# A change to a kernel

A Trainium2 kernel in raw Bass. Each change is traced through the code before it is run; then its result is given, and at the end why.

## The inputs

The reference program's inputs, by name, type and shape:

~~~text
x: float32 [1, 256, 512]
ctx_512: float32 [1, 4096, 128]
L0_xattn_Wq: float32 [2048, 512]
L0_xattn_w_kc_q: float32 [16, 128, 384]
L0_xattn_w_kc_kv: float32 [16, 128, 128]
L0_xattn_W_qr: float32 [16, 384, 64]
L0_xattn_W_kr: float32 [16, 128, 64]
L0_xattn_Wo: float32 [512, 2048]
L0_attn_Wqa: float32 [512, 128]
L0_attn_Wqb: float32 [128, 1536]
L0_attn_Wkva: float32 [512, 192]
L0_attn_Wkvb: float32 [128, 1024]
L0_attn_Wo: float32 [512, 512]
L0_ffn_router_w: float32 [32, 512]
L0_ffn_e_bias: float32 [32]
L0_ffn_W_gate: float32 [32, 512, 256]
L0_ffn_W_up: float32 [32, 512, 256]
L0_ffn_W_down: float32 [32, 256, 512]
L0_ffn_shared_gate: float32 [512, 512]
L0_ffn_shared_up: float32 [512, 512]
L0_ffn_shared_down: float32 [512, 512]
~~~

## The kernel

This version passes the check below. Parts that the changes do not touch are left out, as marked.

~~~python
from contextlib import ExitStack
import numpy as np
import concourse.bass as bass
from concourse import mybir
F32 = mybir.dt.float32
BF16 = mybir.dt.bfloat16
ACT = mybir.ActivationFunctionType
ALU = mybir.AluOpType
AX = mybir.AxisListType
P = 128
T = 256
TT = T // P
D = 512
DC = D // P
L = 4096
LT = L // P
H = 16
NPAIR = H // 2
K = 128
CQ = 384
R = 64
GROUP = 4
SLOTS = 2 * LT // GROUP
HALF = SLOTS // 2
VW = 2 * K + 1
CW = K + 1
NH2 = 16
PE2, NOPE = 64, 32
QW = PE2 + NOPE
V2 = 32
E = 32
FI = 256
FC = FI // P
CAP = 10
SLOT = 32
GE = P // SLOT
NG = E // GE
W_GU = DC * 2 * FI
W_EXP = W_GU + FC * D
RING = 13
RING_LOW, RING_MID = 8, 11
TRIOS = (NG + 2) // 3
QK_BUFS, SM_BUFS = 4, 5
SH_EARLY = 3
XPW = E * CAP + SLOT - CAP
ROUTE_GROUPS, TOP_GROUPS, TOP_EXPERTS, ROUTE_SCALE = 8, 3, 4, 2.5
NEG = -3.0e38
FILL = 3.0e38
EPS = 1e-5
C_ID, C_MASK, C_EARLY, C_ONES, C_IOTA, C_COS, C_SIN = 0, 128, 512, 640, 768, 784, 1040
C_END = 1296
W_PAIR = DC * 2 * K + (CQ // P) * 2 * K + (CQ // P) * 2 * R
CHUNKS = L // 512
MAXIMA = CHUNKS * TT
def plan(first, after):
    keys = [(1, c, c if first else 2 * c - 4) for c in range(0 if first else 2, CHUNKS)]
    keys += [(2, c, SLOTS - 4 + c) for c in range(2)] if after else []
    at = [2, 3, 4, 4, 5, 6, 6, 7, 8, 8, 9, 10, 10, 11, 12, 13] if first else [None, None, *range(BIAS_SLOT)]
    maxima = [(1, m, slot) for m, slot in enumerate(at) if slot is not None]
    maxima += [(2, m, BIAS_SLOT + m) for m in range(2)] if after else []
    return [[[(d, n) for d, n, slot in what if slot == s] for what in (keys, maxima)] for s in range(SLOTS)]
BIAS_SLOT = SLOTS - 2
ENTRY, STEADY, LAST_BUT_ONE, LAST = plan(True, True), plan(False, True), plan(False, False), [[[], []]] * SLOTS
# ... lines 64 to 85 left out
ROPE_AFTER = 3 * (DC + 2) - 1
PER_ROPE = 7
PER_STEP = 2
BEFORE = before_loop()
PAIR_BUFS = 6
def expert(k):
    trio, r = k // GE // 3, k // GE % 3
    each = min(3, NG - 3 * trio)
    return 12 * trio + each * (k % GE) + r
def wait(eng, sem, value):
    if isinstance(value, int) and value <= 0:
        return
    eng.wait_ge(sem, value)
def wait_apart(eng, sem, value, passed):
    if not isinstance(value, int):
        eng.wait_ge(sem, value)
        eng.sem_inc(passed, 1)
    else:
        wait(eng, sem, value)
def layer(nc, a, out):
    with ExitStack() as ctx:
        def sb(name, shape, dt=F32):
            return ctx.enter_context(nc.sbuf_tensor(name, shape, dt))
        def ps(name, cols):
            return ctx.enter_context(nc.psum_tensor(name, [P, cols], F32))
        def sem(name):
            return ctx.enter_context(nc.semaphore(name))
        top = [0]
        arena = sb("arena", [P, 53200])
        def cut(cols, at=None):
            o = top[0] if at is None else at
            if at is None:
                top[0] += cols
            return arena[:, o:o + cols]
# ... lines 120 to 128 left out
        k2 = cut(L).bitcast(BF16).rearrange("p (j l) -> p j l", j=2)
        p_f = cut(2048).rearrange("p (b n) -> p b n", b=2)
        p_hi = cut(1024).bitcast(BF16).rearrange("p (b n) -> p b n", b=2)
        p_lo = cut(1024).bitcast(BF16).rearrange("p (b n) -> p b n", b=2)
        q_at = top[0]
        q1_all = cut(H * T // 2).bitcast(BF16).rearrange("p (h s) -> p h s", h=H)
# ... lines 135 to 225 left out
        b_mm, b_copied, qhk_mm, qhk_copied, q_mm, qhi_done, qlo_done = (
            sem(n) for n in ("b_mm", "b_copied", "qhk_mm", "qhk_copied", "q_mm", "qhi_done", "qlo_done"))
        s_scores, s_phi, s_pf, s_hi, s_pv, s_out = (
            sem(n) for n in ("s_scores", "s_phi", "s_pf", "s_hi", "s_pv", "s_out"))
        s_plo = [sem(n) for n in ("s_plo_even", "s_plo_odd")]
        s_kmm, s_khi, s_kfree, s_mmm, s_mfree = (sem(n) for n in ("s_kmm", "s_khi", "s_kfree", "s_mmm", "s_mfree"))
        s_mx, s_negm, s_tmm, s_bias, s_rsum = (sem(n) for n in ("s_mx", "s_negm", "s_tmm", "s_bias", "s_rsum"))
        k_copied = [[sem(f"k_copied{j}{half}") for half in range(2)] for j in range(2)]
        q_copied = [sem(f"q_copied{j}") for j in range(2)]
        qmax_copied, next_copied = sem("qmax_copied"), sem("next_copied")
        ctx_done = sem("ctx_done")
        ct_mm, ct_copied, lat_mm, lat_copied, o1_mm, x1_done = (
# ... lines 238 to 253 left out
        sh_mm, sh_silu, sh_done, gu_mm, gu_silu, hid_done, hT_mm, hT_copied, y_mm, y_copied, comb_mm, x3_done = (
            sem(n) for n in ("sh_mm", "sh_silu", "sh_done", "gu_mm", "gu_silu", "hid_done", "hT_mm", "hT_copied",
                             "y_mm", "y_copied", "comb_mm", "x3_done"))
        sp_passed, pool_passed = sem("sp_passed"), sem("pool_passed")
        block = ctx.enter_context(nc.Block())
        @block.sync
        def _(sp):
            sp.dma_start(x, a["x"].rearrange("a (s p) d -> p (a s) d", p=P)).then_inc(ld_x, 16)
            sp.dma_start(const, a["const"]).then_inc(ld_const, 16)
            def load_pair(n):
                if n >= PAIR_BUFS:
                    sp.wait_ge(b_mm, 2 * (n - PAIR_BUFS + 1))
                sp.dma_start(w_pair[:, n % PAIR_BUFS, :], a["w_pair"][n]).then_inc(ld_pair[n % PAIR_BUFS], 16)
            def load_context(n):
                t = slice(8 * n, 8 * n + 8)
                sp.dma_start(ctx_in[:, t, :], a["ctx"][:, t, :]).then_inc(ld_ctx[n], 16)
                sp.dma_start(rope[:, t], a["rope"][:, t]).then_inc(ld_ctx[n], 16)
# ... lines 271 to 280 left out
            def copy_keys(q):
                def keys_of(j, half):
                    src, c = slice(R * j, R * j + R), slice(L // 2 * half, L // 2 * (half + 1))
                    wait_apart(sp, s_kfree, q * CHUNKS + CHUNKS // 2 * (half + 1), sp_passed)
                    wait_apart(sp, s_scores, (q - 1) * SLOTS + HALF * j + HALF // 2 * (half + 1), sp_passed)
                    sp.dma_start(k1[0:R, j, c], k_hi[src, c]).then_inc(k_copied[j][half], 16)
                    sp.dma_start(k1[R:2 * R, j, c], k_lo[src, c]).then_inc(k_copied[j][half], 16)
                    sp.dma_start(k2[0:R, j, c], k_hi[src, c]).then_inc(k_copied[j][half], 16)
                def queries_of(j):
                    wait_apart(sp, s_scores, (q - 1) * SLOTS + HALF * (j + 1), sp_passed)
                    sp.dma_start(q1[:, j, :], q1_all[:, bass.ds(q * 2 + j, 1), :].rearrange("p a s -> p (a s)")).then_inc(q_copied[j], 16)
                    sp.dma_start(q2[0:R, j, :], q2_all[0:R, bass.ds(q * 2 + j, 1), :].rearrange("p a s -> p (a s)")).then_inc(q_copied[j], 16)
                keys_of(0, 0)
                queries_of(0)
                keys_of(1, 0)
                keys_of(0, 1)
                keys_of(1, 1)
                queries_of(1)
            sp.wait_ge(qhi_done, 2)
            sp.wait_ge(qlo_done, 2)
            copy_keys(0)
            sp.wait_ge(qhi_done, H)
            sp.wait_ge(qlo_done, H)
            sp.dma_start(w_a, a["w_a"]).then_inc(ld_wa, 16)
            sp.dma_start(w_router, a["w_router"]).then_inc(ld_router, 16)
            sp.dma_start(bias_e, a["e_bias"].partition_broadcast(P)).then_inc(ld_bias, 16)
            sp.dma_start(wkv, a["w_kv"]).then_inc(ld_wkv, 16)
            sp.dma_start(wo1, a["w_o1"]).then_inc(ld_wo1, 16)
            with sp.Fori(1, NPAIR) as q:
                copy_keys(q)
            sp.wait_ge(s_pv, NPAIR * SLOTS)
            sp.dma_start(w_qb, a["w_qb"]).then_inc(ld_qb, 16)
            sp.dma_start(w_kvb, a["w_kvb"]).then_inc(ld_kvb, 16)
            sp.wait_ge(ctx_done, H)
            sp.dma_start(wo2, a["w_o2"]).then_inc(ld_wo2, 16)
            def load_expert(k, part, done):
                sp.dma_start(ring[k % RING][:, part], a["w_exp"][expert(k)][:, part]).then_inc(done[k % RING], 16)
            gate_up, down = slice(0, W_GU), slice(W_GU, W_EXP)
            def load_whole(k):
                load_expert(k, gate_up, ld_gu)
                load_expert(k, down, ld_down)
            for k in range(RING_LOW):
                load_whole(k)
            sp.wait_ge(o1_mm, H + 1)
            for k in range(RING_LOW, RING_MID):
                load_whole(k)
            sp.wait_ge(q2_mm, NH2)
            sp.dma_start(sh_in, a["w_shared_in"].rearrange("p (i n c k) -> p i n c k", i=DC, n=2, c=DC)).then_inc(ld_shared[0], 16)
            sp.wait_ge(pT_mm, NH2)
            load_whole(RING_MID)
            sp.wait_ge(x2_mm, TT)
            sp.dma_start(sd, a["w_shared_out"].rearrange("p (c n) -> p c n", c=DC)).then_inc(ld_shared[1], 16)
            sp.wait_ge(sh_mm, SH_EARLY)
            load_whole(RING_MID + 1)
            for g in range((E - RING + GE - 1) // GE):
                new = range(RING + GE * g, min(RING + GE * (g + 1), E))
                sp.wait_ge(gu_mm, g + 1)
                for k in new:
                    load_expert(k, gate_up, ld_gu)
                sp.wait_ge(y_mm, g + 1)
                for k in new:
                    load_expert(k, down, ld_down)
            for s in range(TT):
                sp.wait_ge(x3_done, s + 1)
                sp.dma_start(out.rearrange("a (s p) d -> p (a s) d", p=P)[:, s, :], x[:, s, :]).then_inc(stored, 16)
            sp.wait_ge(stored, TT * 16)
        @block.gpsimd
        def _(pool):
            for n in range(4):
                pool.wait_ge(ld_ctx[n], 32)
                wait(pool, kr_done, n - 1)
                t = slice(8 * n, 8 * n + 8)
                for half in range(2):
                    sin = rope[:, t, 1, 32 * half:32 * half + 32].unsqueeze(3).to_broadcast([P, 8, 32, 2])
                    o = slice(64 * half, 64 * half + 64)
                    i = slice(64 - 64 * half, 128 - 64 * half)
                    nc.gpsimd.tensor_tensor(kr2[:, n % 2, :, o].rearrange("p t (i e) -> p t i e", e=2),
                                            ctx_in[:, t, i].rearrange("p t (i e) -> p t i e", e=2),
                                            sin, ALU.mult).then_inc(rot_done, 1)
            def bring(q):
                wait_apart(pool, s_mmm, q * MAXIMA, pool_passed)
                nc.gpsimd.tensor_copy(q_max, q1_all[:, bass.ds(q * 2, 2), :]).then_inc(qmax_copied, 1)
                nc.gpsimd.tensor_copy(wkr_now[:, 0, :], wkr_hi[:, bass.ds(q * P, P)]).then_inc(qmax_copied, 1)
                nc.gpsimd.tensor_copy(wkr_now[:, 1, :], wkr_lo[:, bass.ds(q * P, P)]).then_inc(qmax_copied, 1)
            def bring_next(q):
                if not (isinstance(q, int) and q == 2):
                    wait_apart(pool, s_mmm, (q - 1) * MAXIMA + 2, pool_passed)
                nc.gpsimd.tensor_copy(q_max_next, q1_all[:, bass.ds(q * 2, 2), :]).then_inc(next_copied, 1)
                nc.gpsimd.tensor_copy(wkr_next[:, 0, :], wkr_hi[:, bass.ds(q * P, P)]).then_inc(next_copied, 1)
                nc.gpsimd.tensor_copy(wkr_next[:, 1, :], wkr_lo[:, bass.ds(q * P, P)]).then_inc(next_copied, 1)
            def low_part(p, s):
                wait_apart(pool, s_pf, p * SLOTS + s + 1, pool_passed)
                wait_apart(pool, s_pv, p * SLOTS + s - 1, pool_passed)
                nc.gpsimd.tensor_tensor(p_lo[:, s % 2, :], p_f[:, s % 2, :], p_hi[:, s % 2, :], ALU.subtract).then_inc(s_plo[0], 1)
            pool.wait_ge(qhi_done, 2)
            pool.wait_ge(wkr_split, 2)
            bring(0)
            pool.wait_ge(kr_done, 4)
            pool.wait_ge(qmax_copied, 3)
            one2 = float(np.array([0x3F803F80], np.uint32).view(np.float32)[0])
            nc.gpsimd.memset(arena[R:R + 1, k2_at:k2_at + L], one2).then_inc(ones_done, 1)
            pool.wait_ge(ones_done, 1)
            def normalise(h):
                o = ctx_all[:, :, bass.ds(h, 1), :].rearrange("p s a d -> p (s a) d")
                wait_apart(pool, s_rsum, h + 1, pool_passed)
                nc.gpsimd.tensor_tensor(o, raw[:, :, 0:K], rsum.unsqueeze(2).to_broadcast([P, TT, K]), ALU.mult).then_inc(ctx_done, 1)
            pool.wait_ge(qhi_done, H)
            bring(1)
            def body(p, after=True):
                for s in range(0, SLOTS, 2):
                    if s == 0 and not (isinstance(p, int) and p == 0):
                        normalise(p * 2 - 1)
                    if s == HALF:
                        normalise(p * 2)
                    low_part(p, s)
                    if after and s == 4:
                        bring_next(p + 2)
                    if after and s == BIAS_SLOT - 2:
                        bring(p + 2)
            body(0)
            with pool.Fori(1, NPAIR - 2) as p:
                body(p)
            body(NPAIR - 2, after=False)
            body(NPAIR - 1, after=False)
            normalise(H - 1)
            for h in range(NH2):
                pool.wait_ge(q2_turned, 2 * h + 2)
                q = qk[0:PE2, h % QK_BUFS, 0:T]
                nc.gpsimd.tensor_tensor(q, q, rope_b[0:PE2, h % 2, :], ALU.add).then_inc(q2_done, 1)
            pool.wait_ge(pT_mm, NH2)
            pool.wait_ge(q2_done, NH2)
            nc.gpsimd.memset(ow, 0.0).then_inc(cleared, 1)
            pool.wait_ge(x2_mm, TT)
            nc.gpsimd.memset(xpT[:, :, E * CAP:XPW], 0.0).then_inc(cleared, 1)
            pool.wait_ge(xp_mm, DC)
            pool.wait_ge(ow_done, 2 * TT)
            nc.gpsimd.memset(hT, 0.0).then_inc(cleared, 1)
        @block.scalar
        def _(act):
            def std(n):
                m = mv.rearrange("p (s c) -> p s c", c=4)
                for s in range(TT):
                    act.wait_ge(ln_var, TT * (n - 1) + s + 1)
                    nc.scalar.activation(m[:, s, 2:3], m[:, s, 1:2], ACT.Sqrt).then_inc(ln_std, 1)
                for s in range(TT):
                    act.wait_ge(ln_tr, TT * (n - 1) + s + 1)
                    nc.scalar.copy(xnT[:, :, P * s:P * s + P], psE[s].rearrange("p (c s) -> p c s", c=DC)).then_inc(ln_T, 1)
            std(1)
            def rope_high(n):
                act.wait_ge(kr_done, n + 1)
                nc.scalar.copy(vx[:, 8 * n:8 * n + 8, 0:K], kr[:, n % 2]).then_inc(vhi_done, 1)
                act.wait_ge(krT_done, n + 1)
                nc.scalar.copy(kt_hi[:, 1024 * n:1024 * n + 1024], psS[0][:, :]).then_inc(kthi_done, 1)
                if n == 2:
                    act.wait_ge(ld_wkr, 16)
                    nc.scalar.copy(wkr_hi, wkr_in).then_inc(wkr_split, 1)
            def query(what, h):
                if what == "hk":
                    act.wait_ge(qhk_mm, h + 1)
                    wait(act, q_mm, h - 1)
                    nc.scalar.copy(qhk[:, h % 2, :], psO[h % 2][:, 0:T]).then_inc(qhk_copied, 1)
                elif what == "b":
                    act.wait_ge(b_mm, h + 1)
                    nc.scalar.copy(b_dup[:, h % 2, :].rearrange("p (a r) -> p a r", a=2),
                                   psF[h % 2][:, 0:R].unsqueeze(1).to_broadcast([P, 2, R])).then_inc(b_copied, 1)
                else:
                    act.wait_ge(q_mm, h + 1)
                    nc.scalar.copy(q1_all[:, h, :], psF[h % 2][:, T:2 * T]).then_inc(qhi_done, 1)
            def keys_high(q, c):
                act.wait_ge(s_kmm, q * CHUNKS + c + 1)
                if c % (CHUNKS // 2) == 0:
                    wait(act, k_copied[0][c // (CHUNKS // 2)], q * 48)
                    wait(act, k_copied[1][c // (CHUNKS // 2)], q * 48)
                bank = psE[c % 2] if isinstance(q, int) and q == 0 else psO[1]
                nc.scalar.copy(k_hi[:, 512 * c:512 * c + 512], bank[:, :]).then_inc(s_khi, 1)
            def body(p, todo):
                for s in range(SLOTS):
                    t = p * SLOTS + s
                    act.wait_ge(s_scores, t + 1)
                    wait(act, s_hi, t - 1)
                    wait(act, s_plo[s % 2], p * HALF + s // 2)
                    nc.scalar.activation(p_hi[:, s % 2, :], psS[s % 2][:, :], ACT.Exp).then_inc(s_phi, 1)
                    nc.scalar.activation(p_f[:, s % 2, :], psS[s % 2][:, :], ACT.Exp).then_inc(s_pf, 1)
                    for d, c in todo[s][0]:
                        keys_high(p + d, c)
            for what, n, *rest in BEFORE:
                if what == "rope":
                    rope_high(n)
                elif what == "k":
                    keys_high(0, n)
                elif what not in "mt" and (what != "hk" or rest[0] == DC - 1):
                    query(what, n)
            body(0, ENTRY)
            with act.Fori(1, NPAIR - 2) as p:
                body(p, STEADY)
            body(NPAIR - 2, LAST_BUT_ONE)
            body(NPAIR - 1, LAST)
            for h in range(H):
                act.wait_ge(ct_mm, h + 1)
                wait(act, lat_mm, h - 1)
                nc.scalar.copy(ctxT[:, h % 2, :], psS[0][:, 512 * (h % 2):512 * (h % 2) + T]).then_inc(ct_copied, 1)
            std(2)
            act.wait_ge(qa_mm, 1)
            nc.scalar.copy(qa, psA[0][:, 0:T]).then_inc(qa_copied, 1)
            act.wait_ge(qa_mm, 2)
            nc.scalar.copy(ckv, psA[1][:, 0:T]).then_inc(qa_copied, 1)
            def nope_part(h):
                act.wait_ge(nope_mm, h // 4 + 1)
                wait(act, s2_mm, h - QK_BUFS + 1)
                nc.scalar.copy(qk[PE2:QW, h % QK_BUFS, :], psA[1][NOPE * (h % 4):NOPE * (h % 4 + 1), :]).then_inc(qk_copied, 1)
                if h == 0:
                    for st in range(TT):
                        act.wait_ge(v_mm, st + 1)
                        nc.scalar.copy(v2[:, st, :], psF[st][:, :]).then_inc(v_copied, 1)
            def exps(h):
                m = sm[:, h % SM_BUFS, :]
                act.wait_ge(s2_max, h + 1)
                nc.scalar.activation(m[:, 0:P], m[:, 0:P], ACT.Exp, bias=negm2[:, h, 0:1],
                                     accum_out=sums2[:, 0, h:h + 1]).then_inc(s2_exp, 1)
                nc.scalar.activation(m[:, P:3 * P], m[:, P:3 * P], ACT.Exp, bias=negm2[:, h, 1:2],
                                     accum_out=sums2[:, 1, h:h + 1]).then_inc(s2_exp, 1)
            def weights_back(h):
                act.wait_ge(pT_mm, h + 1)
                wait(act, o2_mm, h - 1)
                nc.scalar.copy(pT[:, h % 2, :], psA[0][:, 0:3 * P]).then_inc(pT_copied, 1)
# ... lines 506 to 517 left out
            def group_silu(g):
                act.wait_ge(gu_mm, g + 1)
                wait(act, hT_mm, g - 1)
                nc.scalar.activation(hid[:, g % 2, :], psF[g % 2][:, 0:FI], ACT.Silu).then_inc(gu_silu, 1)
            def group_back(g):
                act.wait_ge(hT_mm, g + 1)
                if g == 0:
                    act.wait_ge(cleared, 3)
                wait(act, y_mm, g - 2)
                o = CAP * (g % 3)
                nc.scalar.copy(hT[:, g % 3].rearrange("p c (j n) -> p (c j) n", j=GE)[:, :, o:o + CAP],
                               psE[g % 2][:, 0:FI].rearrange("p (j n) -> p j n", n=SLOT)[:, :, 0:CAP]).then_inc(hT_copied, 1)
            def shared_silu(i):
                act.wait_ge(sh_mm, i + 1)
                nc.scalar.activation(hs[:, i, :], sh_bank[i][:, 0:T], ACT.Silu).then_inc(sh_silu, 1)
# ... lines 533 to 548 left out
        @block.vector
        def _(dve):
            def low_query(h):
                dve.wait_ge(qhi_done, h + 1)
                nc.vector.tensor_tensor(q2_all[0:R, h, :], psF[h % 2][0:R, T:2 * T], q1_all[0:R, h, :], ALU.subtract).then_inc(qlo_done, 1)
            steps = [0]
            def link(ins):
                steps[0] += 1
                ins.then_inc(dve_step, 1)
                dve.wait_ge(dve_step, steps[0])
            def moments(n, s):
                st = bn[:, 6 * s:6 * s + 6]
                m = mv[:, 4 * s:4 * s + 4]
                link(nc.vector.bn_stats(st, x[:, s, :]))
                link(nc.vector.bn_aggr(m[:, 0:2], st))
                nc.vector.tensor_scalar_add(m[:, 1:2], m[:, 1:2], EPS).then_inc(ln_var, 1)
            def normalised(n, s):
                m = mv[:, 4 * s:4 * s + 4]
                dve.wait_ge(ln_std, TT * (n - 1) + s + 1)
                link(nc.vector.reciprocal(m[:, 3:4], m[:, 2:3]))
                nc.vector.tensor_scalar(xn[:, s, :], x[:, s, :], m[:, 0:1], m[:, 3:4],
                                        ALU.subtract, ALU.mult).then_inc(ln_xn, 1)
            def residual(s, bank, done):
                nc.vector.tensor_tensor(x[:, s, :], bank[:, :], x[:, s, :], ALU.add).then_inc(done, 1)
                dve.wait_ge(done, s + 1)
            dve.wait_ge(ld_x, 16)
            for s in range(TT):
                moments(1, s)
            for s in range(TT):
                normalised(1, s)
            dve.wait_ge(ld_const, 16)
            nc.vector.tensor_copy(ident_b, ident).then_inc(ident_done, 1)
            link(nc.vector.memset(vx[:, :, K:K + 1], 1.0))
            def rope_rows(n):
                t = slice(8 * n, 8 * n + 8)
                dve.wait_ge(ld_ctx[n], 32)
                wait(dve, vhi_done, n - 1)
                wait(dve, krT_done, n - 1)
                link(nc.vector.tensor_tensor(kr[:, n % 2].rearrange("p t (i e) -> p t i e", e=2),
                                             ctx_in[:, t, :].rearrange("p t (i e) -> p t i e", e=2),
                                             rope[:, t, 0, :].unsqueeze(3).to_broadcast([P, 8, 64, 2]), ALU.mult))
                dve.wait_ge(rot_done, 2 * n + 2)
                nc.vector.tensor_tensor(kr[:, n % 2], kr[:, n % 2], kr2[:, n % 2], ALU.add).then_inc(kr_done, 1)
            def rope_low(n):
                t = slice(8 * n, 8 * n + 8)
                dve.wait_ge(vhi_done, n + 1)
                nc.vector.tensor_tensor(vx[:, t, K + 1:VW], kr[:, n % 2], vx[:, t, 0:K], ALU.subtract).then_inc(vlo_done, 1)
                dve.wait_ge(vlo_done, n + 1)
                dve.wait_ge(kthi_done, n + 1)
                nc.vector.tensor_tensor(kt_lo[:, 1024 * n:1024 * n + 1024], psS[0][:, :],
                                        kt_hi[:, 1024 * n:1024 * n + 1024], ALU.subtract).then_inc(ktlo_done, 1)
                if n == 2:
                    dve.wait_ge(wkr_split, 1)
                    nc.vector.tensor_tensor(wkr_lo, wkr_in, wkr_hi, ALU.subtract).then_inc(wkr_split, 1)
            def keys_low(q, c):
                dve.wait_ge(s_khi, q * CHUNKS + c + 1)
                bank = psE[c % 2] if isinstance(q, int) and q == 0 else psO[1]
                nc.vector.tensor_tensor(k_lo[:, 512 * c:512 * c + 512], bank[:, :], k_hi[:, 512 * c:512 * c + 512], ALU.subtract).then_inc(s_kfree, 1)
            def maximum(q, m):
                c, st = m // TT, m % TT
                dve.wait_ge(s_mmm, q * MAXIMA + m + 1)
                nc.vector.reduce_max(maxes[:, :, st, c], psM[:, :].rearrange("p (j n) -> p j n", j=2), AX.X).then_inc(s_mfree, 1)
                if m == MAXIMA - 1:
                    dve.wait_ge(s_mfree, q * MAXIMA + MAXIMA)
                    nc.vector.reduce_max(mx4, maxes.rearrange("p j s c -> p (j s) c"), AX.X).then_inc(s_mx, 1)
                    dve.wait_ge(s_mx, q + 1)
                    nc.vector.tensor_scalar_mul(negm, mx4, -1.0).then_inc(s_negm, 1)
            def bias_rows(q):
                wait(dve, s_scores, q * SLOTS)
                dve.wait_ge(s_tmm, q + 1)
                nc.vector.tensor_copy(q2[R:R + 1, :, :], psO[1][R:R + 1, :].rearrange("p (j s) -> p j s", j=2)).then_inc(s_bias, 1)
            def head_out(p, j):
                hd = p * 2 + j
                dve.wait_ge(s_pv, hd * HALF + HALF)
                wait(dve, ctx_done, hd)
                nc.vector.tensor_copy(raw, psC).then_inc(s_out, 1)
                dve.wait_ge(s_out, hd + 1)
                nc.vector.reciprocal(rsum, raw[:, :, K]).then_inc(s_rsum, 1)
            def body(p, todo):
                for s in range(SLOTS):
                    t = p * SLOTS + s
                    if s == 0 and not (isinstance(p, int) and p == 0):
                        head_out(p - 1, 1)
                    if s == HALF:
                        head_out(p, 0)
                    keys, maxima = todo[s]
                    if s == BIAS_SLOT and todo is not LAST:
                        bias_rows(p + 1)
                    for d, m in maxima[0:1]:
                        maximum(p + d, m)
                    if s % 2:
                        dve.wait_ge(s_pf, t + 1)
                        wait(dve, s_pv, t - 1)
                        nc.vector.tensor_tensor(p_lo[:, s % 2, :], p_f[:, s % 2, :], p_hi[:, s % 2, :], ALU.subtract).then_inc(s_plo[1], 1)
                    for d, c in keys:
                        keys_low(p + d, c)
                    for d, m in maxima[1:2]:
                        maximum(p + d, m)
            for what, n, *rest in BEFORE:
                if what == "e":
                    low_query(n)
                    if n == 0:
                        rope_rows(0)
                elif what == "rope":
                    if n < 3:
                        rope_rows(n + 1)
                    rope_low(n)
                elif what == "k":
                    keys_low(0, n)
                elif what == "m":
                    maximum(0, n)
                elif what == "t":
                    bias_rows(0)
            body(0, ENTRY)
            with dve.Fori(1, NPAIR - 2) as p:
                body(p, STEADY)
            body(NPAIR - 2, LAST_BUT_ONE)
            body(NPAIR - 1, LAST)
            head_out(NPAIR - 1, 1)
            for h in range(H):
                dve.wait_ge(lat_mm, h + 1)
                wait(dve, o1_mm, h - 1)
                nc.vector.tensor_copy(latT[:, h % 2, :], psA[h % 2][:, 0:T]).then_inc(lat_copied, 1)
            for s in range(TT):
                dve.wait_ge(o1_mm, H + s)
                residual(s, psO[s], x1_done)
                moments(2, s)
            for s in range(TT):
                normalised(2, s)
            cos2, sin2 = const[:, C_COS:C_COS + T], const[:, C_SIN:C_SIN + T]
            def turn(out_ap, bank, b, done):
                nc.vector.tensor_tensor(out_ap, bank[0:PE2, 0:T], cos2[0:PE2, :], ALU.mult).then_inc(done, 1)
                nc.vector.tensor_tensor(rope_b[0:PE2, b, :], bank[PE2:P, 0:T], sin2[PE2:P, :], ALU.mult).then_inc(done, 1)
            dve.wait_ge(kpe_mm, 1)
            kpe = qk[0:PE2, 0, T:2 * T]
            turn(kpe, psO[0], 0, kpe_turned)
            dve.wait_ge(kpe_turned, 2)
            nc.vector.tensor_tensor(kpe, kpe, rope_b[0:PE2, 0, :], ALU.add).then_inc(kpe_done, 1)
            dve.wait_ge(kpe_done, 1)
            scale = float(np.float32(1.0) / np.sqrt(np.float32(QW)))
            for h in range(NH2 + 1):
                if h < NH2:
                    dve.wait_ge(q2_mm, h + 1)
                    wait(dve, s2_mm, h - QK_BUFS + 1)
                    wait(dve, q2_done, h - 1)
                    turn(qk[0:PE2, h % QK_BUFS, 0:T], psE[h % 2], h % 2, q2_turned)
                if h:
                    g = h - 1
                    m = sm[:, g % SM_BUFS, :]
                    dve.wait_ge(s2_mm, h)
                    wait(dve, pT_mm, g - SM_BUFS + 1)
                    link(nc.vector.scalar_tensor_tensor(m, psF[g % 2][:, 0:3 * P], scale, const[:, C_MASK:C_MASK + 3 * P], ALU.mult, ALU.add))
                    nc.vector.tensor_reduce(negm2[:, g, 0:1], m[:, 0:P], AX.X, ALU.max, negate=True)
                    nc.vector.tensor_reduce(negm2[:, g, 1:2], m[:, P:3 * P], AX.X, ALU.max, negate=True).then_inc(s2_max, 1)
            dve.wait_ge(s2_exp, 2 * NH2)
            link(nc.vector.reciprocal(rsum2.rearrange("p s h -> p (s h)"), sums2.rearrange("p s h -> p (s h)")))
            dve.wait_ge(o2_mm, NH2)
            for st in range(TT):
                nc.vector.tensor_tensor(xn[:, st, :].rearrange("p (h v) -> p h v", h=NH2), psO[st][:, :].rearrange("p (h v) -> p h v", h=NH2),
                                        rsum2[:, st, :].unsqueeze(2).to_broadcast([P, NH2, V2]), ALU.mult).then_inc(o2_done, 1)
            for s in range(TT):
                dve.wait_ge(x2_mm, s + 1)
                residual(s, psA[s], x2_done)
                moments(3, s)
                normalised(3, s)
            def te(i):
                return small[i].rearrange("p (t e) -> p t e", t=TT)
            def first(out_ap, v, width, count, top8, left):
                n, spare = slice(0, width), 8 - count
                for t in range(TT):
                    link(nc.vector.max(top8[:, t, :], v[:, t, n]))
                link(nc.vector.memset(top8[:, :, count:8], FILL))
                for t in range(TT):
                    link(nc.vector.match_replace(left[:, t, 0:width + spare], top8[:, t, :], v[:, t, 0:width + spare], NEG))
                return nc.vector.tensor_scalar(out_ap, left[:, :, n], NEG, None, ALU.is_equal)
            pad_g = wide[:, 0:32].rearrange("p (t n) -> p t n", t=TT)
            pad_e = wide[:, 32:112].rearrange("p (t n) -> p t n", t=TT)
            left = wide[:, 112:192].rearrange("p (t n) -> p t n", t=TT)
            top8 = small[1][:, 0:16].rearrange("p (t n) -> p t n", t=TT)
            link(nc.vector.memset(wide[:, 0:112], FILL))
            dve.wait_ge(sig_exp, 1)
            dve.wait_ge(ld_bias, 16)
            sc, scb, sel = te(2), te(3), te(4)
            link(nc.vector.tensor_scalar_add(small[0], small[0], 1.0))
# ... lines 733 to 770 left out
                    nc.vector.tensor_tensor(ow[:, t, SLOT * rows * (e0 // 12):SLOT * rows * (e0 // 12) + SLOT * rows].rearrange("p (j n) -> p j n", n=SLOT)[:, :, 0:width].rearrange("p j (r s) -> p j r s", s=CAP),
                                            oh[:, t, CAP * e0:CAP * (e0 + n)].rearrange("p (j r s) -> p j r s", j=rows, s=CAP),
                                            te(5)[:, t, e0:e0 + n].rearrange("p (j r) -> p j r", j=rows).unsqueeze(3).to_broadcast([P, rows, width // CAP, CAP]), ALU.mult).then_inc(ow_done, 1)
            def shared_product(i):
                dve.wait_ge(sh_silu, i + 1)
                nc.vector.tensor_tensor(hs[:, i, :], sh_bank[i][:, T:2 * T], hs[:, i, :], ALU.mult).then_inc(sh_done, 1)
            for i in range(SH_EARLY):
                shared_product(i)
            def summed(trio):
                dve.wait_ge(y_mm, min(3 * trio + 3, NG))
                wait(dve, comb_mm, trio - 1)
                nc.vector.tensor_copy(y[:, trio % 2, :], psA[trio % 2][:, :]).then_inc(y_copied, 1)
            for g in range(NG):
                dve.wait_ge(gu_silu, g + 1)
                nc.vector.tensor_tensor(hid[:, g % 2, :], psF[g % 2][:, FI:2 * FI], hid[:, g % 2, :], ALU.mult).then_inc(hid_done, 1)
                if g == 0:
                    for i in range(SH_EARLY, DC):
                        shared_product(i)
                if g and g % 3 == 0:
                    summed(g // 3 - 1)
            summed(TRIOS - 1)
            for s in range(TT):
                dve.wait_ge(comb_mm, TRIOS + s)
                nc.vector.tensor_tensor(x[:, s, :], psO[s][:, :], x[:, s, :], ALU.add).then_inc(x3_done, 1)
        @block.tensor
        def _(pe):
            mm = nc.tensor.matmul
            def xn_transposes(n):
                for s in range(TT):
                    pe.wait_ge(ln_xn, TT * (n - 1) + s + 1)
                    for c in range(DC):
                        last = nc.tensor.transpose(psE[s][:, P * c:P * c + P], xn[:, s, P * c:P * c + P], ident)
                    last.then_inc(ln_tr, 1)
            pe.wait_ge(ld_const, 16)
            xn_transposes(1)
            pe.wait_ge(ln_T, 1 * TT)
            def rope_transposes(n):
                pe.wait_ge(kr_done, n + 1)
                wait(pe, ktlo_done, n)
                for i in range(8):
                    last = nc.tensor.transpose(psS[0][:, P * i:P * i + P], kr[:, n % 2, i, :], ident)
                last.then_inc(krT_done, 1)
            def query(what, h, c=0):
                n, j = h // 2, h % 2
                w = w_pair[:, n % PAIR_BUFS, :]
                wq = w[:, 0:DC * 2 * K].rearrange("p (c k) -> p c k", c=DC)
                wk = w[:, DC * 2 * K:DC * 2 * K + 3 * 2 * K].rearrange("p (c k) -> p c k", c=3)
                wr = w[:, DC * 2 * K + 3 * 2 * K:W_PAIR].rearrange("p (c r) -> p c r", c=3)
                if what == "hk":
                    if c == 0:
                        pe.wait_ge(ld_pair[n % PAIR_BUFS], 16 * (n // PAIR_BUFS + 1))
                        wait(pe, qhk_copied, h - 1)
                    last = mm(psO[h % 2][:, 0:T], wq[:, c, K * j:K * j + K], xnT[:, c, :], start=c == 0, stop=c == DC - 1)
                    if c == DC - 1:
                        last.then_inc(qhk_mm, 1)
                elif what == "b":
                    wait(pe, qlo_done, h - 1)
                    wait(pe, qhi_done, h - 1)
                    for c in range(3):
                        last = mm(psF[h % 2][:, 0:R], wk[:, c, K * j:K * j + K], wr[:, c, R * j:R * j + R], start=c == 0, stop=c == 2)
                    last.then_inc(b_mm, 1)
                else:
                    pe.wait_ge(b_copied, h + 1)
                    pe.wait_ge(qhk_copied, h + 1)
                    mm(psF[h % 2][:, T:2 * T], b_dup[:, h % 2, :], qhk[:, h % 2, :], start=True, stop=True).then_inc(q_mm, 1)
            def keys(q, c):
                first = isinstance(q, int) and q == 0
                bank = psE[c % 2] if first else psO[1]
                wait(pe, s_kfree, q * CHUNKS + c - (1 if first else 0))
                w = wkr_now
                if isinstance(q, int) and q < 2:
                    if c == 0:
                        pe.wait_ge(qmax_copied, q * 3 + 3)
                        wait(pe, s_bias, q)
                elif c < 2:
                    w = wkr_next
                    if c == 0:
                        pe.wait_ge(next_copied, q * 3 - 3)
                elif c == 2:
                    pe.wait_ge(qmax_copied, q * 3 + 3)
                    pe.wait_ge(s_bias, q)
                n = slice(512 * c, 512 * c + 512)
                mm(bank[:, :], w[:, 0, :], kt_hi[:, n], start=True, stop=False)
                mm(bank[:, :], w[:, 0, :], kt_lo[:, n], start=False, stop=False)
                mm(bank[:, :], w[:, 1, :], kt_hi[:, n], start=False, stop=True).then_inc(s_kmm, 1)
            def maximum(q, m):
                c, st = m // TT, m % TT
                wait(pe, s_mfree, q * MAXIMA + m)
                if st == 0:
                    pe.wait_ge(s_khi, q * CHUNKS + c + 1)
                queries_of = q_max if c >= 1 or isinstance(q, int) and q < 2 else q_max_next
                for j in range(2):
                    r = slice(R * j, R * j + R)
                    last = mm(psM[:, 512 * j:512 * j + 512], queries_of[r, j, P * st:P * st + P], k_hi[r, 512 * c:512 * c + 512], start=True, stop=True)
                last.then_inc(s_mmm, 1)
            def bias(q, after):
                pe.wait_ge(s_negm, q + 1)
                if not (isinstance(q, int) and q == 0):
                    pe.wait_ge(s_kfree, q * CHUNKS + CHUNKS + (2 if after else 0))
                for j in range(2):
                    for st in range(TT):
                        last = mm(psO[1][R:R + 1, T * j + P * st:T * j + P * st + P], negm[:, TT * j + st:TT * j + st + 1], ident_b, start=True, stop=True)
                last.then_inc(s_tmm, 1)
            def scores(p, s):
                if s == SLOTS:
                    p, s = p + 1, 0
                j, g = s // HALF, s % HALF
                wait(pe, s_pf, p * SLOTS + s - 1)
                if g == 0:
                    pe.wait_ge(k_copied[j][0], p * 48 + 48)
                    pe.wait_ge(q_copied[j], p * 32 + 32)
                    if j == 0:
                        pe.wait_ge(s_bias, p + 1)
                if g == HALF // 2:
                    pe.wait_ge(k_copied[j][1], p * 48 + 48)
                for i in range(GROUP):
                    l = slice(P * (GROUP * g + i), P * (GROUP * g + i) + P)
                    o = psS[s % 2][:, T * i:T * i + T]
                    mm(o, k1[:, j, l], q1[:, j, :], start=True, stop=False)
                    last = mm(o, k2[0:R + 1, j, l], q2[0:R + 1, j, :], start=False, stop=True)
                last.then_inc(s_scores, 1)
            def context_hi(p, s):
                g, t = s % HALF, p * SLOTS + s
                pe.wait_ge(s_phi, t + 1)
                if g == 0:
                    wait(pe, s_out, p * 2 + s // HALF)
                for i in range(GROUP):
                    for st in range(TT):
                        ph = p_hi[:, s % 2, T * i + P * st:T * i + P * st + P]
                        mm(psC[:, st, :], ph, vx[:, GROUP * g + i, 0:CW], start=g == 0 and i == 0 and st == 0, stop=False, skip_group_check=True)
                        last = mm(psC[:, st, 0:K], ph, vx[:, GROUP * g + i, CW:VW], start=False, stop=False, skip_group_check=True)
                last.then_inc(s_hi, 1)
            def context_lo(p, s):
                g = s % HALF
                pe.wait_ge(s_plo[s % 2], p * HALF + s // 2 + 1)
                for i in range(GROUP):
                    for st in range(TT):
                        last = mm(psC[:, st, :], p_lo[:, s % 2, T * i + P * st:T * i + P * st + P], vx[:, GROUP * g + i, 0:CW],
                                  start=False, stop=g == HALF - 1 and i == GROUP - 1, skip_group_check=True)
                last.then_inc(s_pv, 1)
            def body(p, todo):
                for s in range(SLOTS):
                    key_steps, maxima = todo[s]
                    if s < SLOTS - 1:
                        scores(p, s + 1)
                    elif todo is not LAST:
                        scores(p, SLOTS)
                    if s % 2 == 0 and s:
                        context_lo(p, s - 1)
                    if s == 0 and not (isinstance(p, int) and p == 0):
                        context_lo(p - 1, SLOTS - 1)
                    if s == BIAS_SLOT and todo is not LAST:
                        bias(p + 1, todo is not LAST_BUT_ONE)
                    for d, m in maxima[0:1]:
                        maximum(p + d, m)
                    for d, c in key_steps:
                        keys(p + d, c)
                    context_hi(p, s)
                    for d, m in maxima[1:2]:
                        maximum(p + d, m)
                    if s % 2:
                        context_lo(p, s - 1)
            for what, n, *rest in BEFORE:
                if what == "rope":
                    rope_transposes(n)
                elif what == "k":
                    if n == 0:
                        pe.wait_ge(ktlo_done, 4)
                        pe.wait_ge(kthi_done, 4)
                        pe.wait_ge(vlo_done, 4)
                        pe.wait_ge(ident_done, 1)
                    keys(0, n)
                elif what == "m":
                    maximum(0, n)
                elif what == "t":
                    bias(0, False)
                else:
                    query(what, n, *rest)
            pe.wait_ge(qlo_done, H)
            pe.wait_ge(ones_done, 1)
            scores(0, 0)
# ... lines 952 to 955 left out
            body(NPAIR - 1, LAST)
            context_lo(NPAIR - 1, SLOTS - 1)
            pe.wait_ge(ctx_done, H)
            pe.wait_ge(s_out, H)
# ... lines 960 to 993 left out
            def values():
                for st in range(TT):
                    mm(psF[st][:, :], ckv[:, P * st:P * st + P], w_vb, start=True, stop=True).then_inc(v_mm, 1)
            def queries(h):
                if h == 0:
                    pe.wait_ge(ld_qb, 16)
                if h % 4 == 0:
                    wait(pe, qk_copied, h)
                    w = slice(NOPE * h, NOPE * (h + 4))
                    mm(psA[1][:, 0:T], w_qn[:, w], qa, start=True, stop=True)
                    mm(psA[1][:, T:2 * T], w_kn[:, w], ckv, start=True, stop=True).then_inc(nope_mm, 1)
                wait(pe, q2_turned, 2 * h - 2)
                mm(psE[h % 2][:, 0:T], w_qb[:, h, :], qa, start=True, stop=True).then_inc(q2_mm, 1)
            def scores2(h):
                if h == 0:
                    pe.wait_ge(kpe_spread, 1)
                    pe.wait_ge(v_copied, TT)
                pe.wait_ge(q2_done, h + 1)
                pe.wait_ge(qk_copied, h + 1)
                wait(pe, s2_max, h - 1)
                q, k = qk[0:QW, h % QK_BUFS, 0:T], qk[0:QW, h % QK_BUFS, T:2 * T]
                mm(psF[h % 2][:, 0:P], q[:, 0:P], k[:, 0:P], start=True, stop=True)
                mm(psF[h % 2][:, P:3 * P], q[:, P:T], k, start=True, stop=True).then_inc(s2_mm, 1)
            def transposes2(h):
                pe.wait_ge(s2_exp, 2 * h + 2)
                wait(pe, pT_copied, h)
                for i in range(3):
                    last = nc.tensor.transpose(psA[0][:, P * i:P * i + P], sm[:, h % SM_BUFS, P * i:P * i + P], ident)
                last.then_inc(pT_mm, 1)
            def values2(h):
                pe.wait_ge(pT_copied, h + 1)
                w = slice(V2 * h, V2 * h + V2)
                mm(psO[0][:, w], pT[:, h % 2, 0:P], v2[:, 0, w], start=True, stop=True)
                mm(psO[1][:, w], pT[:, h % 2, P:2 * P], v2[:, 0, w], start=True, stop=False)
                mm(psO[1][:, w], pT[:, h % 2, 2 * P:3 * P], v2[:, 1, w], start=False, stop=True).then_inc(o2_mm, 1)
# ... lines 1029 to 1057 left out
            def shared_hidden(i):
                if i == 0:
                    pe.wait_ge(ld_shared[0], 16)
                for n in range(2):
                    for c in range(DC):
                        last = mm(sh_bank[i][:, T * n:T * n + T], sh_in[:, i, n, c, :], xnT[:, c, :], start=c == 0, stop=c == DC - 1)
                last.then_inc(sh_mm, 1)
            def shared_out(i):
                if i == 0:
                    pe.wait_ge(ld_shared[1], 16)
                    pe.wait_ge(sh_done, DC)
                for st in range(TT):
                    mm(psO[st][:, :], hs[:, i, P * st:P * st + P], sd[:, i, :], start=i == 0, stop=False)
# ... lines 1071 to 1085 left out
            def weights_by_slot():
                pe.wait_ge(ow_done, 2 * TT)
                for trio in range(TRIOS):
                    for st in range(TT):
                        o = T * trio + P * st
                        last = nc.tensor.transpose(psM[:, o:o + P], ow[:, st, P * trio:P * trio + P], ident)
                last.then_inc(owT_mm, 1)
            pe.wait_ge(xp_copied, DC)
            def gate_up(g):
# ... lines 1095 to 1099 left out
                for c in range(DC):
                    if c == DC - 1 and g:
                        hidden_back(g - 1)
                    for j in range(GE):
# ... lines 1104 to 1108 left out
            def hidden_back(g):
                pe.wait_ge(hid_done, g + 1)
                wait(pe, hT_copied, g - 1)
                for c in range(FC):
                    last = nc.tensor.transpose(psE[g % 2][:, P * c:P * c + P], hid[:, g % 2, P * c:P * c + P], ident)
                last.then_inc(hT_mm, 1)
            def down(g):
# ... lines 1116 to 1123 left out
                for c in range(FC):
                    for j in range(GE):
                        k = GE * g + j
                        o = 2 * FI * DC + D * c
                        last = mm(psA[trio % 2][SLOT * j:SLOT * j + SLOT, :], hT[:, g % 3, c, SLOT * j:SLOT * j + SLOT], ring[k % RING][:, o:o + D],
                                  start=g % 3 == 0 and c == 0, stop=(g % 3 == 2 or g == NG - 1) and c == FC - 1, skip_group_check=True)
                last.then_inc(y_mm, 1)
            def combine(trio):
                pe.wait_ge(y_copied, trio + 1)
                for st in range(TT):
                    last = mm(psO[st][:, :], owT[:, trio, P * st:P * st + P], y[:, trio % 2, :], start=False, stop=trio == TRIOS - 1)
                    if st == TT - 1 or trio == TRIOS - 1:
                        last.then_inc(comb_mm, 1)
# ... lines 1137 to 1140 left out
            for g in range(1, NG):
                gate_up(g)
                if g % 3 == 1 and g > 1:
                    combine(g // 3 - 1)
                down(g - 1)
# ... lines 1146 to 1171 left out
def rows(w, parts=P):
    return np.asarray(w).reshape(-1, parts, w.shape[1]).transpose(1, 0, 2)
# ... lines 1174 to 1207 left out
def kernel(**inputs):
    import concourse.bacc as bacc
    from concourse.bass_utils import run_bass_kernel_spmd
    nc = bacc.Bacc("TRN2", target_bir_lowering=False, num_devices=1)
    arrays = lay_out(inputs)
    aps = {n: nc.dram_tensor(n, v.shape, F32, kind="ExternalInput").ap() for n, v in arrays.items()}
    out = nc.dram_tensor("out", (1, T, D), F32, kind="ExternalOutput").ap()
    layer(nc, aps, out)
    r = run_bass_kernel_spmd(nc, [arrays], core_ids=[0])
    return r.results[0]["out"]
~~~

## The check

Each version is built for the chip and then run in the instruction-level simulator with its race detector on. The run must end, and the outputs must be finite and agree with the reference within bounds. A version can fail by a data race, a semaphore race, a deadlock, NaN or inf, wrong values, a read of memory that it has not written, or a refusal by the build. The simulator fills memory that was never written with NaN and refuses most reads of bytes that still belong to an earlier tile.

## Change 1, to the kernel above

~~~diff
--- before.py
+++ after.py
@@ -368,10 +368,6 @@
                 nc.gpsimd.tensor_copy(q_max_next, q1_all[:, bass.ds(q * 2, 2), :]).then_inc(next_copied, 1)
                 nc.gpsimd.tensor_copy(wkr_next[:, 0, :], wkr_hi[:, bass.ds(q * P, P)]).then_inc(next_copied, 1)
                 nc.gpsimd.tensor_copy(wkr_next[:, 1, :], wkr_lo[:, bass.ds(q * P, P)]).then_inc(next_copied, 1)
-            def low_part(p, s):
-                wait_apart(pool, s_pf, p * SLOTS + s + 1, pool_passed)
-                wait_apart(pool, s_pv, p * SLOTS + s - 1, pool_passed)
-                nc.gpsimd.tensor_tensor(p_lo[:, s % 2, :], p_f[:, s % 2, :], p_hi[:, s % 2, :], ALU.subtract).then_inc(s_plo[0], 1)
             pool.wait_ge(qhi_done, 2)
             pool.wait_ge(wkr_split, 2)
             bring(0)
@@ -392,7 +388,6 @@
                         normalise(p * 2 - 1)
                     if s == HALF:
                         normalise(p * 2)
-                    low_part(p, s)
                     if after and s == 4:
                         bring_next(p + 2)
                     if after and s == BIAS_SLOT - 2:
@@ -636,10 +631,9 @@
                         bias_rows(p + 1)
                     for d, m in maxima[0:1]:
                         maximum(p + d, m)
-                    if s % 2:
-                        dve.wait_ge(s_pf, t + 1)
-                        wait(dve, s_pv, t - 1)
-                        nc.vector.tensor_tensor(p_lo[:, s % 2, :], p_f[:, s % 2, :], p_hi[:, s % 2, :], ALU.subtract).then_inc(s_plo[1], 1)
+                    dve.wait_ge(s_pf, t + 1)
+                    wait(dve, s_pv, t - 1)
+                    nc.vector.tensor_tensor(p_lo[:, s % 2, :], p_f[:, s % 2, :], p_hi[:, s % 2, :], ALU.subtract).then_inc(s_plo[s % 2], 1)
                     for d, c in keys:
                         keys_low(p + d, c)
                     for d, m in maxima[1:2]:
~~~

### Trace

1. The hunks.
 - Hunk 1 deletes Pool's `low_part`: its waits on `s_pf` and `s_pv`, its `pool_passed` increments, the even-buffer write of `p_lo`, and the increment of `s_plo[0]`.
 - Hunk 2 deletes the call, which ran once per even slot in Pool's `body`.
 - Hunk 3 drops `if s % 2` on Vector, so every slot waits `s_pf >= t+1` and `s_pv >= t-1`, writes `p_lo[:, s % 2, :]` and increments `s_plo[s % 2]`.

2. Counts. SLOTS = 16 and HALF = 8. Each pair has 8 even and 8 odd slots, so each `s_plo` semaphore gains 8 per pair. The PE waits `p * HALF + s // 2 + 1`: pair 0 slot 0 gives 1, pair 3 slot 6 gives 28, pair 7 slot 14 gives 64. The even total is 8*8 = 64, so the last wait is met exactly. Each semaphore now has one incrementing engine, in order, so no count can be reached by another increment.

3. Is the even `p_lo` buffer free when Vector writes it? At t = 4 the wait is `s_pv >= 3`, covering `context_lo` of slots 0, 1 and 2. Slot 2 was the last reader of buffer 0. At t = 0 the value is -1 and `wait` skips it, as nothing has read it yet. At p = 1, s = 0 it is 15, covering slot 14. Overwriting is ordered.

4. Are the inputs ready and held? `s_pf >= t+1` follows both exps of slot t, since ACT issues `p_hi` and then `p_f`, and `s_pf` fires on the second, behind it on a strict FIFO. For completion of the first, the PE's `s_phi` is separate. Does `s_pf` alone cover `p_hi`? The Trainium skill's PSUM page calls the ScalarE queue strict FIFO but states no general completion fence. The odd slots use this identical wait on Vector, and the deleted Pool code used it too; the edit adds no weaker order. ACT's rewrite at t+2 waits `s_plo[s % 2] >= p * HALF + s // 2`; at t = 4 that is 2, meaning slots 0 and 2 have been subtracted. Held.

5. Operands: fp32 minus bf16 into bf16, all SBUF, all 128 partitions. The same `tensor_tensor` form already ran on Vector for odd slots. There is no PSUM operand, so no new bank access. No new same-engine read follows the write; its reader is the PE, through `s_plo`.

6. Can Vector now block itself on an even slot? Slot t needs `s_pv >= t-1`. For s = 4 this is `context_lo(2)`, at the end of PE step 3. Before it the PE needs from Vector the low parts up to 2 and the maxima and keys of steps up to 3, which Vector served earlier. `s_pf >= 5` needs `scores(4)`, issued at the start of step 3, and ACT's wait for low part 2, already done. Closed.

7. ENTRY slot 4 has maxima m = 2 and m = 3. Vector does m = 2, low part 4, `keys_low`, then m = 3. PE step 4 does scores(5), `context_lo(3)`, m = 2, keys, `context_hi(4)`, m = 3. `context_lo(3)` uses Vector's slot 3 work, and m = 3 needs nothing after low part 4. No cycle.

8. Slot 8: `head_out(p, 0)` now precedes low part 8 and waits for 8 context parts. The last, `context_lo(7)`, opens PE step 8 after scores(9), which needs only exp 7. `ctx_done` comes from Pool's earlier `normalise`. Slot 0 in the loop behaves alike: `head_out(p-1, 1)` needs `context_lo(15)`, whose odd part Vector already made.

9. Slot 14: `bias_rows(p+1)` precedes low part 14. It needs scores(15), which needs exp 13 and low part 11, then `bias`, whose `s_negm` came at slot 13 and whose `s_kfree` came from slots 12 and 13. None needs low part 14. At slot 15, scores(SLOTS) needs `s_bias`, already given. LAST has no bias.

10. Pool lost its pacing waits. Does any remaining Pool write lean on them? `bring(q)` waits `s_mmm >= 16q`, after the last maximum of pair q-1 and hence its keys. `bring_next(q)` waits `(q-1)*16 + 2`; for q = 3 that is 34, after m = 1 of pair 2, issued in slot 15, behind keys(2, 1) in slot 13. `normalise(h)` waits `s_rsum >= h+1`.

11. `bring_next(2)` has no wait of its own and formerly followed low part 4. Now it follows `qhi_done >= H` and `bring(1)`'s `s_mmm >= 16`. The first reader of `wkr_next` waits `next_copied >= 3`; there is no earlier reader. Its arena placement is left out, so an overlay cannot be excluded, but query products and pair-0 maxima are already complete by then.

12. After the loops, reuse of the `p_f`/`p_lo` space is gated by `s_pv >= NPAIR * SLOTS`, which follows every low part. Pool's tail has its own waits (`q2_turned`, `pT_mm`).

13. Weighing: counts, buffer reuse and order all close. The riskiest new access is Vector's even-slot write of `p_lo`, closed by `wait(dve, s_pv, t - 1)`; the residue is `bring_next(2)` running earlier into an unseen placement. The values are the same subtraction. The forecast is a pass.

Verdict before the run: it passes the check (chance of passing: 91 in 100).

### Result

The version failed with a data race.

~~~text
RaceCondition: Single-core race (core 0)
READ(arena) without proper synchronization with prior op WRITE(arena) which is Pool instruction #25, but this READ is only synchronized with Pool instructions through #23.
Prior Instruction I-322 :  PL TensorCopy wait:S[s_mmm]>=32 out=[dt.bfloat16@arena_set+97088:[[106400, 128], [1, 512]]] in=[dt.bfloat16@arena_set+50208:[[106400, 128], [1, 512]]]  update:S[qmax_copied]++1
Current Instruction I-3493 :  PE Matmult wait:S[s_khi]>=R[PE_tmp_3490] out=[dt.float32@psM_set:[[1024, 128], [1, 512]]] in=[dt.bfloat16@arena_set+16928:[[106400, 64], [1, 512]], dt.bfloat16@arena_set+97088:[[106400, 64], [1, 128]]] start_tensor_calc=True stop_tensor_calc=True tile_size=(64, 128) tile_position=(0, 0) 
~~~

## Trying a fix

The prior line is the `q_max` copy of `bring(2)` (`s_mmm>=32`, 2*16); the current line is a PE matmul of `maximum(2, 2)` (c = 1), reading `q_max` in slot 0 of the loop's first body. It waits for `s_khi`, not for `qmax_copied`; `keys(2, 2)` has that wait, but the PE issues it after this maximum. Formerly `bring(2)` stood between Pool's low parts 12 and 14, and `context_lo(0, 14)` in PE slot 15 waited `s_plo[0] >= 8`, which followed the copy. Hunks 1 and 3 moved that increment to Vector. The first `q_max` read of each pair from 2 on needs `qmax_copied >= q * 3 + 3`. `maximum` is the place, since it leaves the work order alone. `q_max_next` needs nothing: `keys(q, 0)` waits for `next_copied` before m = 0.

~~~diff
--- before.py
+++ after.py
@@ -852,4 +852,6 @@
                 wait(pe, s_mfree, q * MAXIMA + m)
                 if st == 0:
+                    if c == 1 and not (isinstance(q, int) and q < 2):
+                        pe.wait_ge(qmax_copied, q * 3 + 3)
                     pe.wait_ge(s_khi, q * CHUNKS + c + 1)
                 queries_of = q_max if c >= 1 or isinstance(q, int) and q < 2 else q_max_next
~~~

All three copies of `bring(q)` now precede m = 2 of pair q; later maxima follow in PE order. `bring(q)` needs only `s_mmm >= 16 * q`, met at slot 13 of the body before, so nothing waits in a circle. The next increments need `s_mmm >= 16 * (q + 1)`, after this wait. For q = 7 the count is 24, exactly the eight brings. The remaining risk is a later access that also leaned on Pool's pacing. Chance of passing: 88 in 100.

The patched version passed the check.

The run confirms that PE's missing wait on `qmax_copied` was the fault and that nothing else fails this check behind it; the patched version was not run on a chip. PE's calls of `body` before the last are in the left-out lines 952 to 955; the try takes them to have the same form as those of the other engines, and the register in the message's `s_khi` wait fits a loop body. It cures the fault and keeps the whole change. The maximum waits for all three copies though it reads only the first; `keys(q, 2)`, later in the same slot, makes the same wait. The same wait before `maxima[0:1]` in PE's `body` would also do.

## Why change 1 failed

The deciding rule is that a read must be synchronised with the write before it; the overview skill page agrees that engines are ordered only by semaphores. Before the change a later Pool increment, awaited by PE, carried that order for the copy.

A chip could read the preceding pair's queries and form a wrong maximum. Whether the final output would visibly change is not run.

The trace in hindsight. Step 10 went wrong. It asked "Does any remaining Pool write lean on them?", and checked only that `bring`, `bring_next` and `normalise` do not write too early. It never asked who waits for `bring` to finish. Step 2 counted `s_plo` correctly but treated the change of incrementing engine as neutral.

Listing the `q_max` readers would have shown it. `queries_of = q_max if c >= 1 ...` becomes live at m = 2, `range(BIAS_SLOT)` puts that m in slot 0, and `2 * c - 4` puts c = 2 there as well. The maximum is issued first, and its waits in the failing version are only `s_mfree` and `s_khi`.

Step 13 therefore named the wrong riskiest access. Step 4 also leaned partly on the odd slots already using the same wait, although no fault came of that. The counts in steps 2, 6, 8 and 9 hold on recount.

To carry over. When work moves off an engine, list that engine's other earlier reads and writes and check whether conflicting accesses on other engines were ordered after them only through the moved instruction's semaphore. Check the first such access against the waits that stand before it in issue order.
